# Earlier first-layer weight loading and splitting in two pieces, with reordered group transposes, table evacuation and first-layer waits, in a hand-synchronised DLRM tower kernel

A Trainium2 kernel in raw Bass, reviewed for correctness before it was run.

## The reference

~~~python
import numpy as np
import jax
import jax.numpy as jnp
def _softmax(x, axis=-1):
    return jax.nn.softmax(x, axis=axis)
def _gelu(x):
    return jax.nn.gelu(x, approximate=True)
def _silu(x):
    return jax.nn.silu(x)
def _sigmoid(x):
    return jax.nn.sigmoid(x)
def _layernorm(x, axis=-1, eps=1e-05):
    m = jnp.mean(x, axis=axis, keepdims=True)
    v = jnp.var(x, axis=axis, keepdims=True)
    return (x - m) / jnp.sqrt(v + eps)
def _scatter_add(tgt, idx, src, axis=0):
    return tgt.at[idx].add(src)
def _segment_sum(src, seg, n):
    return jax.ops.segment_sum(src, seg, n)
kernel_name = 'mk_dlrm_tower_d1_rec_r8_eaf02a'
def setup_inputs(seed: int=0):
    np.random.seed(seed)
    _w = jnp.asarray
    def _rec_inputs():
        import jax
        import jax.numpy as jnp
        _tk = jax.random.key(seed)
        ids = jnp.stack([jax.random.randint(jax.random.fold_in(_tk, 200 + f), (512,), 0, v, jnp.int32) for f, v in enumerate([125000, 1250, 1250, 12500, 1250, 12500, 12500, 1000, 1250, 1250, 12500, 1250, 12500, 12500, 1000, 12500, 1250, 1000, 1250, 1000, 1000, 12500, 1000, 1000, 1000, 1000])], axis=1)
        tbl_0 = 0.05 * jax.random.normal(jax.random.fold_in(_tk, 500 + 0), (125000, 128), jnp.float32)
        tbl_1 = 0.05 * jax.random.normal(jax.random.fold_in(_tk, 500 + 1), (1250, 128), jnp.float32)
        tbl_2 = 0.05 * jax.random.normal(jax.random.fold_in(_tk, 500 + 2), (1250, 128), jnp.float32)
        tbl_3 = 0.05 * jax.random.normal(jax.random.fold_in(_tk, 500 + 3), (12500, 128), jnp.float32)
        tbl_4 = 0.05 * jax.random.normal(jax.random.fold_in(_tk, 500 + 4), (1250, 128), jnp.float32)
        tbl_5 = 0.05 * jax.random.normal(jax.random.fold_in(_tk, 500 + 5), (12500, 128), jnp.float32)
        tbl_6 = 0.05 * jax.random.normal(jax.random.fold_in(_tk, 500 + 6), (12500, 128), jnp.float32)
        tbl_7 = 0.05 * jax.random.normal(jax.random.fold_in(_tk, 500 + 7), (1000, 128), jnp.float32)
        tbl_8 = 0.05 * jax.random.normal(jax.random.fold_in(_tk, 500 + 8), (1250, 128), jnp.float32)
        tbl_9 = 0.05 * jax.random.normal(jax.random.fold_in(_tk, 500 + 9), (1250, 128), jnp.float32)
        tbl_10 = 0.05 * jax.random.normal(jax.random.fold_in(_tk, 500 + 10), (12500, 128), jnp.float32)
        tbl_11 = 0.05 * jax.random.normal(jax.random.fold_in(_tk, 500 + 11), (1250, 128), jnp.float32)
        tbl_12 = 0.05 * jax.random.normal(jax.random.fold_in(_tk, 500 + 12), (12500, 128), jnp.float32)
        tbl_13 = 0.05 * jax.random.normal(jax.random.fold_in(_tk, 500 + 13), (12500, 128), jnp.float32)
        tbl_14 = 0.05 * jax.random.normal(jax.random.fold_in(_tk, 500 + 14), (1000, 128), jnp.float32)
        tbl_15 = 0.05 * jax.random.normal(jax.random.fold_in(_tk, 500 + 15), (12500, 128), jnp.float32)
        tbl_16 = 0.05 * jax.random.normal(jax.random.fold_in(_tk, 500 + 16), (1250, 128), jnp.float32)
        tbl_17 = 0.05 * jax.random.normal(jax.random.fold_in(_tk, 500 + 17), (1000, 128), jnp.float32)
        tbl_18 = 0.05 * jax.random.normal(jax.random.fold_in(_tk, 500 + 18), (1250, 128), jnp.float32)
        tbl_19 = 0.05 * jax.random.normal(jax.random.fold_in(_tk, 500 + 19), (1000, 128), jnp.float32)
        tbl_20 = 0.05 * jax.random.normal(jax.random.fold_in(_tk, 500 + 20), (1000, 128), jnp.float32)
        tbl_21 = 0.05 * jax.random.normal(jax.random.fold_in(_tk, 500 + 21), (12500, 128), jnp.float32)
        tbl_22 = 0.05 * jax.random.normal(jax.random.fold_in(_tk, 500 + 22), (1000, 128), jnp.float32)
        tbl_23 = 0.05 * jax.random.normal(jax.random.fold_in(_tk, 500 + 23), (1000, 128), jnp.float32)
        tbl_24 = 0.05 * jax.random.normal(jax.random.fold_in(_tk, 500 + 24), (1000, 128), jnp.float32)
        tbl_25 = 0.05 * jax.random.normal(jax.random.fold_in(_tk, 500 + 25), (1000, 128), jnp.float32)
        _rk = jax.random.fold_in(_tk, 7)
        r_dense_features = -0.000520686 + 1.00062 * jax.random.normal(jax.random.fold_in(_rk, 101), (512, 128), jnp.float32)
        W_top1 = 0.0405887 * jax.random.normal(jax.random.fold_in(_tk, 801), (607, 512), jnp.float32)
        W_top2 = 0.0441942 * jax.random.normal(jax.random.fold_in(_tk, 802), (512, 256), jnp.float32)
        W_top3 = 0.0625 * jax.random.normal(jax.random.fold_in(_tk, 803), (256, 1), jnp.float32)
        b_top1 = jnp.zeros((512,), jnp.float32)
        b_top2 = jnp.zeros((256,), jnp.float32)
        return (r_dense_features, ids, tbl_0, tbl_1, tbl_2, tbl_3, tbl_4, tbl_5, tbl_6, tbl_7, tbl_8, tbl_9, tbl_10, tbl_11, tbl_12, tbl_13, tbl_14, tbl_15, tbl_16, tbl_17, tbl_18, tbl_19, tbl_20, tbl_21, tbl_22, tbl_23, tbl_24, tbl_25, W_top1, b_top1, W_top2, b_top2, W_top3)
    r_dense_features, ids, tbl_0, tbl_1, tbl_2, tbl_3, tbl_4, tbl_5, tbl_6, tbl_7, tbl_8, tbl_9, tbl_10, tbl_11, tbl_12, tbl_13, tbl_14, tbl_15, tbl_16, tbl_17, tbl_18, tbl_19, tbl_20, tbl_21, tbl_22, tbl_23, tbl_24, tbl_25, W_top1, b_top1, W_top2, b_top2, W_top3 = _rec_inputs()
    def _L0_rec_setup():
        import jax, jax.numpy as jnp
        import numpy as np
        NUM_SPARSE = 26
        EMBED_DIM = 128
        BATCH = 2048
        key = jax.random.key(seed)
        k1, k2 = jax.random.split(key)
        dense_features = jax.random.normal(k1, (BATCH, EMBED_DIM), dtype=jnp.float32)
        sparse_features = jax.random.normal(k2, (BATCH, NUM_SPARSE, EMBED_DIM), dtype=jnp.float32)
        return {'dense_features': dense_features, 'sparse_features': sparse_features}
    _L0_rec_all = _L0_rec_setup()
    _L0_rec_in = {k: v for k, v in _L0_rec_all.items() if k in ()}
    del _L0_rec_all
    return {'r_dense_features': r_dense_features, 'ids': ids, 'tbl_0': tbl_0, 'tbl_1': tbl_1, 'tbl_2': tbl_2, 'tbl_3': tbl_3, 'tbl_4': tbl_4, 'tbl_5': tbl_5, 'tbl_6': tbl_6, 'tbl_7': tbl_7, 'tbl_8': tbl_8, 'tbl_9': tbl_9, 'tbl_10': tbl_10, 'tbl_11': tbl_11, 'tbl_12': tbl_12, 'tbl_13': tbl_13, 'tbl_14': tbl_14, 'tbl_15': tbl_15, 'tbl_16': tbl_16, 'tbl_17': tbl_17, 'tbl_18': tbl_18, 'tbl_19': tbl_19, 'tbl_20': tbl_20, 'tbl_21': tbl_21, 'tbl_22': tbl_22, 'tbl_23': tbl_23, 'tbl_24': tbl_24, 'tbl_25': tbl_25, 'W_top1': W_top1, 'b_top1': b_top1, 'W_top2': W_top2, 'b_top2': b_top2, 'W_top3': W_top3}
def reference(r_dense_features, ids, tbl_0, tbl_1, tbl_2, tbl_3, tbl_4, tbl_5, tbl_6, tbl_7, tbl_8, tbl_9, tbl_10, tbl_11, tbl_12, tbl_13, tbl_14, tbl_15, tbl_16, tbl_17, tbl_18, tbl_19, tbl_20, tbl_21, tbl_22, tbl_23, tbl_24, tbl_25, W_top1, b_top1, W_top2, b_top2, W_top3):
    import jax
    import jax.numpy as jnp
    def _L0_rec_ref(dense_features, sparse_features):
        import jax, jax.numpy as jnp
        import numpy as np
        NUM_SPARSE = 26
        EMBED_DIM = 128
        BATCH = 2048
        F = NUM_SPARSE + 1
        combined = jnp.concatenate([dense_features[:, None, :], sparse_features], axis=1)
        interactions = jnp.einsum('bfd,bgd->bfg', combined, combined)
        iu, ju = jnp.triu_indices(F, k=1)
        interactions_flat = interactions[:, iu, ju]
        return jnp.concatenate([dense_features, interactions_flat], axis=1)
    e = jnp.stack([tbl_0[ids[:, 0]], tbl_1[ids[:, 1]], tbl_2[ids[:, 2]], tbl_3[ids[:, 3]], tbl_4[ids[:, 4]], tbl_5[ids[:, 5]], tbl_6[ids[:, 6]], tbl_7[ids[:, 7]], tbl_8[ids[:, 8]], tbl_9[ids[:, 9]], tbl_10[ids[:, 10]], tbl_11[ids[:, 11]], tbl_12[ids[:, 12]], tbl_13[ids[:, 13]], tbl_14[ids[:, 14]], tbl_15[ids[:, 15]], tbl_16[ids[:, 16]], tbl_17[ids[:, 17]], tbl_18[ids[:, 18]], tbl_19[ids[:, 19]], tbl_20[ids[:, 20]], tbl_21[ids[:, 21]], tbl_22[ids[:, 22]], tbl_23[ids[:, 23]], tbl_24[ids[:, 24]], tbl_25[ids[:, 25]]], axis=1)
    z = _L0_rec_ref(r_dense_features, e)
    z = z.reshape(z.shape[0], -1)
    h = jnp.concatenate([z, r_dense_features], axis=1)
    h = jnp.maximum(h @ W_top1 + b_top1, 0.0)
    h = jnp.maximum(h @ W_top2 + b_top2, 0.0)
    y = h @ W_top3
    return y
_drawn_inputs = setup_inputs
def setup_inputs(seed=0):
    import zlib
    import numpy as np
    out = dict(_drawn_inputs(seed))
    spreads = {'b_top1': (0.0, 0.1), 'b_top2': (0.0, 0.1)}
    factors = {}
    for name, (base, spread) in spreads.items():
        noise = np.random.default_rng([zlib.crc32(name.encode()), seed]).standard_normal(out[name].shape)
        drawn = base * np.exp(spread * noise) if base else spread * noise
        out[name] = jnp.asarray(drawn.astype(out[name].dtype))
    for name, factor in factors.items():
        out[name] = (out[name] * factor).astype(out[name].dtype)
    return out
~~~

## The kernel before

This version passed the check below.

~~~python
import concourse.bass as bass
from concourse import mybir
from contextlib import ExitStack
BATCH = 512
D = 128
P = 128
ROWS = [125000, 1250, 1250, 12500, 1250, 12500, 12500, 1000, 1250, 1250, 12500, 1250, 12500,
        12500, 1000, 12500, 1250, 1000, 1250, 1000, 1000, 12500, 1000, 1000, 1000, 1000]
NUM_SPARSE = len(ROWS)
F = NUM_SPARSE + 1
H1, H2 = 512, 256
NT = BATCH // P
ONE_HOT = [7, 14, 17, 19, 20, 22, 23, 24]
GATHERED = [i for i in range(NUM_SPARSE) if i not in ONE_HOT]
ORDER = [0] + [i + 1 for i in ONE_HOT + GATHERED]
G0 = 1 + len(ONE_HOT)
KR = 125
C = ROWS[ONE_HOT[0]] // KR
GROUPS = [GATHERED[i:i + 4] for i in range(0, len(GATHERED), 4)]
NG = len(GATHERED)
AFTER_QUARTER = [[[0, 1], [2], [3, 4], []], [[0], [1], [2], [3]]]
Q = 32
SLOTS = 6
FOLDED = F - 1 - P // Q * SLOTS
G1 = 1 + FOLDED
NQ = 4
QS = P // NQ
PAIR = 2 * P
PARTS = SLOTS + 1
TABLE_RING = 3
SPLIT_RING = 3
OH_RING = 6
W1_ORDER = [SLOTS] + list(range(SLOTS))
ACT_CHUNKS = [[C - 1] if k % 2 == 0 else [3, C - 1] for k in range(len(ONE_HOT))]
def made_by_act(k, c):
    return sum(map(len, ACT_CHUNKS[:k])) + len([i for i in ACT_CHUNKS[k] if i < c])
def made_by_dve(k, c):
    return C * k + c - made_by_act(k, c)
def pair_rows():
    row = D
    for a in range(F):
        for b in range(a + 1, F):
            f, g = sorted((ORDER.index(a), ORDER.index(b)))
            if g < G1:
                yield F + f, g - 1, row
            else:
                yield Q * ((g - G1) // SLOTS) + f, (g - G1) % SLOTS, row
            row += 1
def dlrm_tower(nc, dense_t, idx_dram, oh_ids, tables, w1_dram, wd_dram, b1_dram, w2_dram, b2_dram, w3_dram, out):
    fp32 = mybir.dt.float32
    f32r = mybir.dt.float32r
    i32 = mybir.dt.int32
    ALU = mybir.AluOpType
    ACT = mybir.ActivationFunctionType
    ctx = ExitStack()
    with ctx:
        def sb(name, shape, dt=fp32):
            return ctx.enter_context(nc.sbuf_tensor(name, shape, dt))
        def sem(name):
            return ctx.enter_context(nc.semaphore(name))
        idx = sb("idx", [P, NT, NUM_SPARSE], i32)
        rows = sb("rows", [P, 2, NG, D])
        space = sb("space", [P, PARTS * H1])
        table = space[:, 0:TABLE_RING * C * D].rearrange("p (r n) -> p r n", r=TABLE_RING)
        w1 = space[:, :].rearrange("p (c n) -> p c n", c=PARTS)
        table_hi = sb("table_hi", [P, SPLIT_RING, C * D], f32r)
        table_lo = sb("table_lo", [P, SPLIT_RING, C * D], f32r)
        ids_all = sb("ids_all", [P, TABLE_RING, BATCH], i32)
        square = sb("square", [P, BATCH])
        one = sb("one", [P, 1])
        one_hot = sb("one_hot", [P, OH_RING, BATCH], f32r)
        row_no_i = sb("row_no_i", [P, C], i32)
        row_no = sb("row_no", [P, C])
        minus_row_no = sb("minus_row_no", [P, C])
        ident = sb("ident", [P, P])
        e_t = sb("e_t", [D, BATCH, Q])
        dense = sb("dense", [D, BATCH])
        dense_hi = sb("dense_hi", [D, BATCH], f32r)
        dense_lo = sb("dense_lo", [D, BATCH], f32r)
        z = sb("z", [P, SLOTS, P])
        z_hi = sb("z_hi", [P, SLOTS, PAIR], f32r)
        z_lo = sb("z_lo", [P, SLOTS, PAIR], f32r)
        w1_hi = sb("w1_hi", [P, PARTS, H1], f32r)
        w1_lo = sb("w1_lo", [P, PARTS, H1], f32r)
        w2 = sb("w2", [P, H1 // P, H2])
        w3 = sb("w3", [P, H2 // P])
        b1 = sb("b1", [P, H1 // P])
        b2 = sb("b2", [P, H2 // P])
        h1 = sb("h1", [P, H1 // P, PAIR])
        h2 = square[:, :].rearrange("p (m b) -> p m b", m=H2 // P)
        y = sb("y", [1, BATCH])
        ps = ctx.enter_context(nc.psum_tensor("ps", [P, 8 * 512], fp32))
        bank = ps[:, :].rearrange("p (k n) -> p k n", k=8)
        gram = ps[:, :].rearrange("p (k t n) -> p k t n", k=4, n=P)
        l1_bank = [4, 5, 0, 1]
        idx_in = sem("idx_in")
        dense_in = sem("dense_in")
        ids_in = [sem(f"ids_in{i}") for i in range(TABLE_RING)]
        table_in = [[sem(f"table_in{i}_{h}") for h in range(2)] for i in range(TABLE_RING)]
        w_in = sem("w_in")
        wd_in = sem("wd_in")
        w1_in = sem("w1_in")
        rows_in = [[sem(f"rows_in{t}_{q}") for q in range(len(GROUPS))] for t in range(NT)]
        cleared = sem("cleared")
        ident_ready = sem("ident_ready")
        iota_ready = sem("iota_ready")
        row_no_ready = sem("row_no_ready")
        pad_ready = sem("pad_ready")
        z_cleared = sem("z_cleared")
        copies_ready = sem("copies_ready")
        folded_act = sem("folded_act")
        folded_dve = sem("folded_dve")
        dense_ready = sem("dense_ready")
        dense_hi_ready = sem("dense_hi_ready")
        dense_lo_ready = sem("dense_lo_ready")
        w1_summed = sem("w1_summed")
        w1_hi_ready = sem("w1_hi_ready")
        w1_lo_ready = sem("w1_lo_ready")
        hi_ready = sem("hi_ready")
        lo_ready = sem("lo_ready")
        squared = sem("squared")
        one_hot_dve = sem("one_hot_dve")
        one_hot_act = sem("one_hot_act")
        one_hot_used = sem("one_hot_used")
        transposed = sem("transposed")
        table_kept = sem("table_kept")
        kept_act = sem("kept_act")
        kept_dve = sem("kept_dve")
        gram_done = sem("gram_done")
        z_act = sem("z_act")
        z_dve = sem("z_dve")
        z_hi_ready = sem("z_hi_ready")
        z_lo_ready = sem("z_lo_ready")
        h1_done = sem("h1_done")
        h1_act = sem("h1_act")
        h1_dve = sem("h1_dve")
        h2_done = sem("h2_done")
        h2_act = sem("h2_act")
        h2_dve = sem("h2_dve")
        y_done = sem("y_done")
        y_kept = sem("y_kept")
        stored = sem("stored")
        def half_cols(h):
            return slice(h * C // 2 * D, (h + 1) * C // 2 * D)
        def wait_groups(eng, n):
            eng.wait_ge(kept_act, (n + 1) // 2)
            if n >= 2:
                eng.wait_ge(kept_dve, n // 2)
        def group_places(t, q):
            f = G0 + 4 * q
            return e_t[:, t * P:(t + 1) * P, f:f + len(GROUPS[q])].rearrange("p b f -> p f b")
        def group_bank(t, q):
            k = q if t == 0 else 6 + (t * len(GROUPS) + q) % 2
            return bank[:, k, 0:P * len(GROUPS[q])].rearrange("p (f b) -> p f b", b=P)
        def take_interactions(copy, eng, folded, t, q, quadrants):
            i = NQ * t + q
            two_banks = gram[:, i % (2 * NQ) % 3, :, :]
            def take(s, j, rows, g0, n):
                b0 = QS * q + s
                return copy(z[Q * j:Q * j + rows, 0:n, b0:b0 + QS - 3:4].rearrange("p c t -> p t c"),
                            two_banks[Q * s:Q * s + rows, :, F * s + g0:F * s + g0 + n])
            for s in quadrants:
                take(s, 0, Q, 1, FOLDED).then_inc(folded, 1)
            for s in quadrants:
                for j in range(1, 4):
                    take(s, j, Q, G1 + SLOTS * j, SLOTS)
            if i == 0:
                eng.wait_ge(z_cleared, 1)
            eng.wait_ge(folded, len(quadrants) * (i + 1))
            for s in quadrants:
                last = take(s, 0, F, G1, SLOTS)
            return last
        def z_cols(t, q):
            b0 = QS * q
            return slice(b0, b0 + QS), slice(t % 2 * P + b0, t % 2 * P + b0 + QS)
        block = ctx.enter_context(nc.Block())
        @block.sync
        def _(sp):
            sp.dma_start(idx[:], idx_dram).then_inc(idx_in, 16)
            for k, f in enumerate(ONE_HOT):
                slot = k % TABLE_RING
                src = tables[f].rearrange("(p c) d -> p (c d)", p=KR)
                if k >= TABLE_RING:
                    sp.wait_ge(one_hot_dve, made_by_dve(k - TABLE_RING + 1, 0))
                    sp.wait_ge(one_hot_act, made_by_act(k - TABLE_RING + 1, 0))
                sp.dma_start(ids_all[:, slot, :], oh_ids[k:k + 1, :].partition_broadcast(P)).then_inc(ids_in[slot], 16)
                if k >= TABLE_RING:
                    sp.wait_ge(hi_ready, 2 * (k - TABLE_RING + 1))
                    sp.wait_ge(lo_ready, 2 * (k - TABLE_RING + 1))
                for h in range(2):
                    cols = half_cols(h)
                    sp.dma_start(table[0:112, slot, cols], src[0:112, cols]).then_inc(table_in[slot][h], 16)
                    sp.dma_start(table[112:KR, slot, cols], src[112:KR, cols]).then_inc(table_in[slot][h], 16)
                if k == 0:
                    sp.dma_start(dense[:], dense_t).then_inc(dense_in, 16)
            sp.dma_start(w2[:], w2_dram).then_inc(w_in, 16)
            sp.dma_start(w3[:], w3_dram).then_inc(w_in, 16)
            sp.dma_start(b1[:], b1_dram).then_inc(w_in, 16)
            sp.dma_start(b2[:], b2_dram).then_inc(w_in, 16)
            sp.dma_start(w1[:, SLOTS, :], wd_dram[0]).then_inc(wd_in, 16)
            sp.dma_start(h1[:, 0:2, :].rearrange("p n b -> p (n b)"), wd_dram[1]).then_inc(wd_in, 16)
            sp.wait_ge(hi_ready, 2 * len(ONE_HOT))
            sp.wait_ge(lo_ready, 2 * len(ONE_HOT))
            sp.dma_start(w1[:, 0:SLOTS, :], w1_dram).then_inc(w1_in, 16)
            sp.wait_ge(y_kept, NT // 2)
            sp.dma_start(out, y[:]).then_inc(stored, 16)
            sp.wait_ge(stored, 16)
        @block.gpsimd
        def _(pool):
            nc.gpsimd.iota(row_no_i[:], pattern=[[1, C]], base=0, channel_multiplier=C).then_inc(iota_ready, 1)
            nc.gpsimd.memset(ident[:], 0.0).then_inc(cleared, 1)
            pool.wait_ge(cleared, 1)
            nc.gpsimd.affine_select(out=ident[:], in_=ident[:], compare_op=ALU.not_equal, fill=1.0, base=0,
                                    pattern=[[-1, P]], channel_multiplier=1).then_inc(ident_ready, 1)
            pool.wait_ge(idx_in, 16)
            for t in range(NT):
                for n, f in enumerate(GATHERED):
                    if t >= 2 and n % 4 == 0:
                        pool.wait_ge(transposed, (t - 2) * len(GROUPS) + n // 4 + 1)
                    nc.gpsimd.indirect_dma_start(
                        out=rows[:, t % 2, n, :], out_offset=None, in_=tables[f],
                        in_offset=bass.IndirectOffsetOnAxis(ap=idx[:, t, f:f + 1], axis=0),
                    ).then_inc(rows_in[t][n // 4], 16)
        @block.vector
        def _(dve):
            nc.vector.memset(e_t[:, :, F + FOLDED:Q], 0.0).then_inc(pad_ready, 1)
            nc.vector.memset(z[0:Q, FOLDED:SLOTS, :], 0.0).then_inc(z_cleared, 1)
            dve.wait_ge(iota_ready, 1)
            nc.vector.tensor_copy(row_no[:], row_no_i[:]).then_inc(row_no_ready, 1)
            nc.vector.tensor_scalar(minus_row_no[:], row_no_i[:], -1.0, None, ALU.mult).then_inc(row_no_ready, 1)
            nc.vector.memset(one[:], 1.0).then_inc(row_no_ready, 1)
            dve.wait_ge(row_no_ready, 3)
            def table_rest(k, h):
                cols = half_cols(h)
                dve.wait_ge(hi_ready, 2 * k + h + 1)
                if k >= SPLIT_RING:
                    dve.wait_ge(one_hot_used, C * (k - SPLIT_RING + 1))
                nc.vector.tensor_tensor(table_lo[0:KR, k % SPLIT_RING, cols], table[0:KR, k % TABLE_RING, cols],
                                        table_hi[0:KR, k % SPLIT_RING, cols].bitcast(fp32), ALU.subtract
                                        ).then_inc(lo_ready, 1)
            for k in range(len(ONE_HOT)):
                for c in range(C):
                    if k == 0 and c == 2:
                        table_rest(0, 0)
                    if c == 3:
                        table_rest(k, 1)
                    if c == C - 1 and k + 1 < len(ONE_HOT):
                        table_rest(k + 1, 0)
                    if c in ACT_CHUNKS[k]:
                        continue
                    if c == 0:
                        dve.wait_ge(ids_in[k % TABLE_RING], 16 * (k // TABLE_RING + 1))
                    n = C * k + c
                    if n >= OH_RING:
                        dve.wait_ge(one_hot_used, n - OH_RING + 1)
                    nc.vector.tensor_scalar(one_hot[0:KR, n % OH_RING, :], ids_all[0:KR, k % TABLE_RING, :],
                                            row_no[0:KR, c:c + 1], None, ALU.is_equal).then_inc(one_hot_dve, 1)
            def keep_groups(t, qs):
                for q in qs:
                    n = t * len(GROUPS) + q
                    if n % 2:
                        dve.wait_ge(transposed, n + 1)
                        nc.vector.tensor_copy(group_places(t, q), group_bank(t, q)).then_inc(kept_dve, 1)
            def z_rest(i):
                cols, pair_cols = z_cols(i // NQ, i % NQ)
                dve.wait_ge(z_hi_ready, i + 1)
                nc.vector.tensor_tensor(z_lo[:, :, pair_cols], z[:, :, cols], z_hi[:, :, pair_cols].bitcast(fp32),
                                        ALU.subtract).then_inc(z_lo_ready, 1)
            keep_groups(0, range(len(GROUPS)))
            dve.wait_ge(dense_hi_ready, 1)
            nc.vector.tensor_tensor(dense_lo[:], dense[:], dense_hi[:].bitcast(fp32), ALU.subtract
                                    ).then_inc(dense_lo_ready, 1)
            dve.wait_ge(wd_in, 32)
            nc.vector.tensor_tensor(w1[:, SLOTS, :], w1[:, SLOTS, :], h1[:, 0:2, :].rearrange("p n b -> p (n b)"),
                                    ALU.add).then_inc(w1_summed, 1)
            for t in range(NT):
                for q in range(NQ):
                    i = NQ * t + q
                    dve.wait_ge(gram_done, i + 1)
                    if i >= NQ:
                        dve.wait_ge(z_hi_ready, i - NQ + 1)
                        dve.wait_ge(z_lo_ready, i - NQ + 1)
                    take_interactions(nc.vector.tensor_copy, dve, folded_dve, t, q, (0, 1)).then_inc(z_dve, 1)
                    if t < NT - 1:
                        keep_groups(t + 1, AFTER_QUARTER[t % 2][q])
                    if q or t % 2:
                        z_rest(i - 1)
                    if q == NQ - 1 and t % 2:
                        z_rest(i)
                    if i < PARTS:
                        c = W1_ORDER[i]
                        dve.wait_ge(w1_hi_ready, i + 1)
                        nc.vector.tensor_tensor(w1_lo[:, c, :], w1[:, c, :], w1_hi[:, c, :].bitcast(fp32),
                                                ALU.subtract).then_inc(w1_lo_ready, 1)
                if t % 2 == 0:
                    continue
                u = t // 2
                if u == 0:
                    dve.wait_ge(w_in, 16 * 4)
                for n in (1, 3):
                    dve.wait_ge(h1_done, 4 * u + n + 1)
                    nc.vector.tensor_scalar(h1[:, n, :], bank[:, l1_bank[n], 0:PAIR], b1[:, n:n + 1], 0.0,
                                            ALU.add, ALU.max).then_inc(h1_dve, 1)
                if t < NT - 1:
                    keep_groups(t + 1, range(4, len(GROUPS)))
                dve.wait_ge(h2_done, 2 * u + 2)
                nc.vector.tensor_scalar(h2[:, 1, :], bank[:, 3, 0:PAIR], b2[:, 1:2], 0.0, ALU.add, ALU.max
                                        ).then_inc(h2_dve, 1)
        @block.scalar
        def _(act):
            def keep_table(k):
                act.wait_ge(one_hot_used, C * (k + 1))
                nc.scalar.copy(e_t[:, :, 1 + k], bank[:, 6 + k % 2, :]).then_inc(table_kept, 1)
            def round_table(k, h):
                cols = half_cols(h)
                act.wait_ge(table_in[k % TABLE_RING][h], 32 * (k // TABLE_RING + 1))
                if k >= SPLIT_RING:
                    act.wait_ge(one_hot_used, C * (k - SPLIT_RING + 1))
                nc.scalar.copy(table_hi[0:KR, k % SPLIT_RING, cols], table[0:KR, k % TABLE_RING, cols]
                               ).then_inc(hi_ready, 1)
            def make_one_hot(k, c, half):
                made = made_by_act(k, c)
                if c == ACT_CHUNKS[k][0]:
                    act.wait_ge(ids_in[k % TABLE_RING], 16 * (k // TABLE_RING + 1))
                if made:
                    act.wait_ge(one_hot_act, made)
                nc.scalar.activation(square[0:KR, :], ids_all[0:KR, k % TABLE_RING, :], ACT.Square,
                                     bias=minus_row_no[0:KR, c:c + 1]).then_inc(squared, 1)
                if k + 1 < len(ONE_HOT):
                    for h in half:
                        round_table(k + 1, h)
                n = C * k + c
                if n >= OH_RING:
                    act.wait_ge(one_hot_used, n - OH_RING + 1)
                act.wait_ge(squared, made + 1)
                nc.scalar.activation(one_hot[0:KR, n % OH_RING, :], square[0:KR, :], ACT.Relu,
                                     bias=one[0:KR, :], scale=-2.0).then_inc(one_hot_act, 1)
            round_table(0, 0)
            round_table(0, 1)
            act.wait_ge(row_no_ready, 3)
            for k in range(len(ONE_HOT)):
                halves = [[0, 1]] if len(ACT_CHUNKS[k]) == 1 else [[0], [1]]
                for c, half in zip(ACT_CHUNKS[k], halves):
                    make_one_hot(k, c, half)
                if k >= 1:
                    keep_table(k - 1)
                if k == 2:
                    act.wait_ge(dense_in, 16)
                    nc.scalar.copy(e_t[:, :, 0], dense[:]).then_inc(dense_ready, 1)
                    nc.scalar.copy(e_t[:, :, F], dense[:]).then_inc(copies_ready, 1)
                if k == 4:
                    nc.scalar.copy(dense_hi[:], dense[:]).then_inc(dense_hi_ready, 1)
                    act.wait_ge(table_kept, 1)
                    nc.scalar.copy(e_t[:, :, F + 1], e_t[:, :, 1]).then_inc(copies_ready, 1)
            keep_table(len(ONE_HOT) - 1)
            def keep_groups(t, qs):
                for q in qs:
                    n = t * len(GROUPS) + q
                    if n % 2 == 0:
                        act.wait_ge(transposed, n + 1)
                        nc.scalar.copy(group_places(t, q), group_bank(t, q)).then_inc(kept_act, 1)
            keep_groups(0, range(len(GROUPS)))
            def round_weights(i):
                if i == 0:
                    act.wait_ge(w1_summed, 1)
                if i == 1:
                    act.wait_ge(w1_in, 16)
                c = W1_ORDER[i]
                nc.scalar.copy(w1_hi[:, c, :], w1[:, c, :]).then_inc(w1_hi_ready, 1)
            round_weights(0)
            for t in range(NT):
                for q in range(NQ):
                    i = NQ * t + q
                    act.wait_ge(gram_done, i + 1)
                    if i >= NQ:
                        act.wait_ge(z_hi_ready, i - NQ + 1)
                        act.wait_ge(z_lo_ready, i - NQ + 1)
                    take_interactions(nc.scalar.copy, act, folded_act, t, q, (2, 3)).then_inc(z_act, 1)
                    if t < NT - 1:
                        keep_groups(t + 1, AFTER_QUARTER[t % 2][q])
                    if i + 1 < PARTS:
                        round_weights(i + 1)
                    cols, pair_cols = z_cols(t, q)
                    act.wait_ge(z_act, i + 1)
                    act.wait_ge(z_dve, i + 1)
                    nc.scalar.copy(z_hi[:, :, pair_cols], z[:, :, cols]).then_inc(z_hi_ready, 1)
                if t % 2 == 0:
                    continue
                u = t // 2
                if u == 0:
                    act.wait_ge(w_in, 16 * 4)
                for n in (0, 2):
                    act.wait_ge(h1_done, 4 * u + n + 1)
                    nc.scalar.activation(h1[:, n, :], bank[:, l1_bank[n], 0:PAIR], ACT.Relu, bias=b1[:, n:n + 1]
                                         ).then_inc(h1_act, 1)
                if t < NT - 1:
                    keep_groups(t + 1, range(4, len(GROUPS)))
                act.wait_ge(h2_done, 2 * u + 1)
                nc.scalar.activation(h2[:, 0, :], bank[:, 2, 0:PAIR], ACT.Relu, bias=b2[:, 0:1]).then_inc(h2_act, 1)
                act.wait_ge(y_done, u + 1)
                nc.scalar.copy(y[:, u * PAIR:(u + 1) * PAIR], bank[0:1, 2, PAIR:2 * PAIR]).then_inc(y_kept, 1)
        @block.tensor
        def _(pe):
            def transpose_groups(t, qs):
                for q in qs:
                    n = t * len(GROUPS) + q
                    pe.wait_ge(rows_in[t][q], 16 * len(GROUPS[q]))
                    if t == 1 and q < 2:
                        pe.wait_ge(table_kept, len(ONE_HOT))
                    elif t:
                        wait_groups(pe, n - 1)
                    for i in range(len(GROUPS[q])):
                        last = nc.tensor.transpose(group_bank(t, q)[:, i, :], rows[:, t % 2, 4 * q + i, :], ident[:])
                    last.then_inc(transposed, 1)
            pe.wait_ge(ident_ready, 1)
            n = 0
            for k in range(len(ONE_HOT)):
                if k >= 2:
                    pe.wait_ge(table_kept, k - 1)
                for c in range(C):
                    if c in (0, C // 2):
                        pe.wait_ge(hi_ready, 2 * k + int(c > 0) + 1)
                        pe.wait_ge(lo_ready, 2 * k + int(c > 0) + 1)
                    if c in ACT_CHUNKS[k]:
                        pe.wait_ge(one_hot_act, made_by_act(k, c) + 1)
                    else:
                        pe.wait_ge(one_hot_dve, made_by_dve(k, c) + 1)
                    rows_c = slice(c * D, (c + 1) * D)
                    nc.tensor.matmul(bank[:, 6 + k % 2, :], table_hi[0:KR, k % SPLIT_RING, rows_c],
                                     one_hot[0:KR, n % OH_RING, :], start=c == 0, stop=False)
                    nc.tensor.matmul(bank[:, 6 + k % 2, :], table_lo[0:KR, k % SPLIT_RING, rows_c],
                                     one_hot[0:KR, n % OH_RING, :], start=False, stop=c == C - 1
                                     ).then_inc(one_hot_used, 1)
                    n += 1
                q = k - len(ONE_HOT) + len(GROUPS)
                if q >= 0:
                    transpose_groups(0, [q])
            for t in range(NT):
                u = t // 2
                wait_groups(pe, (t + 1) * len(GROUPS))
                if t == 0:
                    pe.wait_ge(pad_ready, 1)
                    pe.wait_ge(dense_ready, 1)
                    pe.wait_ge(copies_ready, FOLDED)
                for q in range(NQ):
                    i = t % 2 * NQ + q
                    if i >= 3:
                        pe.wait_ge(z_act, NQ * t + q - 2)
                        pe.wait_ge(z_dve, NQ * t + q - 2)
                    elif i == 1 and u:
                        pe.wait_ge(y_kept, u)
                    for g in range(QS // 4):
                        b0 = t * P + q * QS + 4 * g
                        last = nc.tensor.matmul(gram[:, i % 3, g, 0:4 * F],
                                                e_t[:, b0:b0 + 4, :].rearrange("p s f -> p (s f)"),
                                                e_t[:, b0:b0 + 4, 0:F], start=True, stop=True)
                    last.then_inc(gram_done, 1)
                    if t < NT - 1:
                        transpose_groups(t + 1, AFTER_QUARTER[t % 2][q])
                if t % 2 == 0:
                    continue
                cols = slice(u * PAIR, (u + 1) * PAIR)
                def layer1(n, weights, part, x, start=False, stop=False):
                    return nc.tensor.matmul(bank[:, l1_bank[n], 0:PAIR], weights[:, part, n * P:(n + 1) * P], x,
                                            start=start, stop=stop)
                if u == 0:
                    pe.wait_ge(dense_lo_ready, 1)
                    pe.wait_ge(w1_hi_ready, 1)
                    pe.wait_ge(w1_lo_ready, 1)
                pe.wait_ge(z_act, NQ * t + 3)
                pe.wait_ge(z_dve, NQ * t + 3)
                for n in range(H1 // P):
                    layer1(n, w1_hi, SLOTS, dense_hi[:, cols], start=True)
                    layer1(n, w1_hi, SLOTS, dense_lo[:, cols])
                    layer1(n, w1_lo, SLOTS, dense_hi[:, cols])
                if u == 0:
                    pe.wait_ge(w1_hi_ready, PARTS)
                    pe.wait_ge(w1_lo_ready, PARTS)
                pe.wait_ge(z_hi_ready, NQ * (t + 1))
                for n in range(H1 // P):
                    for c in range(SLOTS):
                        layer1(n, w1_hi, c, z_hi[:, c, :])
                        layer1(n, w1_lo, c, z_hi[:, c, :])
                    if n == 0:
                        pe.wait_ge(z_lo_ready, NQ * (t + 1))
                    for c in range(SLOTS):
                        last = layer1(n, w1_hi, c, z_lo[:, c, :], stop=c == SLOTS - 1)
                    last.then_inc(h1_done, 1)
                if t < NT - 1:
                    transpose_groups(t + 1, range(4, len(GROUPS)))
                for m in range(H2 // P):
                    for n in range(H1 // P):
                        if m == 0:
                            if n % 2 == 0:
                                pe.wait_ge(h1_act, 2 * u + n // 2 + 1)
                            else:
                                pe.wait_ge(h1_dve, 2 * u + n // 2 + 1)
                        last = nc.tensor.matmul(bank[:, 2 + m, 0:PAIR], w2[:, n, m * P:(m + 1) * P], h1[:, n, :],
                                                start=n == 0, stop=n == H1 // P - 1)
                    last.then_inc(h2_done, 1)
                y_row = bank[0:1, 2, PAIR:2 * PAIR]
                pe.wait_ge(h2_act, u + 1)
                nc.tensor.matmul(y_row, w3[:, 0:1], h2[:, 0, :], start=True, stop=False)
                pe.wait_ge(h2_dve, u + 1)
                nc.tensor.matmul(y_row, w3[:, 1:2], h2[:, 1, :], start=False, stop=True).then_inc(y_done, 1)
def kernel(**inputs):
    import numpy as np
    import concourse.bacc as bacc
    from concourse.bass_utils import run_bass_kernel_spmd
    ids = np.asarray(inputs["ids"])
    w1 = np.asarray(inputs["W_top1"])
    pairs = D + F * (F - 1) // 2
    w1_laid = np.zeros((P, SLOTS, H1), w1.dtype)
    for p, c, row in pair_rows():
        w1_laid[p, c] = w1[row]
    laid_out = {
        "dense_t": np.asarray(inputs["r_dense_features"]).T,
        "idx": ids.reshape(NT, P, NUM_SPARSE).transpose(1, 0, 2),
        "oh_ids": ids.T[ONE_HOT],
        "w1": w1_laid,
        "wd": np.stack([w1[0:D], w1[pairs:pairs + D]]),
        "b1": np.asarray(inputs["b_top1"]).reshape(H1 // P, P).T,
        "w2": np.asarray(inputs["W_top2"]).reshape(H1 // P, P, H2).transpose(1, 0, 2),
        "b2": np.asarray(inputs["b_top2"]).reshape(H2 // P, P).T,
        "w3": np.asarray(inputs["W_top3"]).reshape(H2 // P, P).T,
    }
    laid_out.update({f"tbl_{i}": inputs[f"tbl_{i}"] for i in range(NUM_SPARSE)})
    nc = bacc.Bacc("TRN2", target_bir_lowering=False, num_devices=1)
    arrays, dram = {}, {}
    for name, a in laid_out.items():
        a = np.ascontiguousarray(a)
        arrays[f"in_{name}"] = a
        dram[name] = nc.dram_tensor(f"in_{name}", a.shape, mybir.dt.from_np(a.dtype), kind="ExternalInput").ap()
    out = nc.dram_tensor("out_y", (1, BATCH), mybir.dt.float32, kind="ExternalOutput").ap()
    dlrm_tower(nc, dram["dense_t"], dram["idx"], dram["oh_ids"], [dram[f"tbl_{i}"] for i in range(NUM_SPARSE)],
               dram["w1"], dram["wd"], dram["b1"], dram["w2"], dram["b2"], dram["w3"], out)
    result = run_bass_kernel_spmd(nc, [arrays], core_ids=[0])
    return result.results[0]["out_y"].reshape(BATCH, 1)
~~~

## The change

The first-layer weights share SBUF with the ring of one-hot tables. The change loads the two weight parts over the first free ring slot as soon as its last table has been split, and rounds and splits them before the interaction loop, leaving four parts for inside it. TensorE transposes each gathered group of the first batch tile before a table's matmuls instead of after, so ScalarE can keep those groups while the last table is still accumulating. The wait for the kept tables moves in front of the first Gram matmul, and the first layer starts its first two output banks one quarter earlier.

~~~diff
--- before.py
+++ after.py
@@ -29,9 +29,11 @@
 PARTS = SLOTS + 1
 TABLE_RING = 3
 SPLIT_RING = 3
 OH_RING = 6
-W1_ORDER = [SLOTS] + list(range(SLOTS))
+EARLY = list(range(len(ONE_HOT) % TABLE_RING * C * D // H1, (len(ONE_HOT) % TABLE_RING + 1) * C * D // H1))
+LATE = [c for c in range(SLOTS) if c not in EARLY]
+W1_ORDER = [SLOTS] + EARLY + LATE
 ACT_CHUNKS = [[C - 1] if k % 2 == 0 else [3, C - 1] for k in range(len(ONE_HOT))]
 def made_by_act(k, c):
     return sum(map(len, ACT_CHUNKS[:k])) + len([i for i in ACT_CHUNKS[k] if i < c])
 def made_by_dve(k, c):
@@ -98,9 +100,10 @@
         ids_in = [sem(f"ids_in{i}") for i in range(TABLE_RING)]
         table_in = [[sem(f"table_in{i}_{h}") for h in range(2)] for i in range(TABLE_RING)]
         w_in = sem("w_in")
         wd_in = sem("wd_in")
-        w1_in = sem("w1_in")
+        w1_early = sem("w1_early")
+        w1_late = sem("w1_late")
         rows_in = [[sem(f"rows_in{t}_{q}") for q in range(len(GROUPS))] for t in range(NT)]
         cleared = sem("cleared")
         ident_ready = sem("ident_ready")
         iota_ready = sem("iota_ready")
@@ -198,11 +201,14 @@
             sp.dma_start(b1[:], b1_dram).then_inc(w_in, 16)
             sp.dma_start(b2[:], b2_dram).then_inc(w_in, 16)
             sp.dma_start(w1[:, SLOTS, :], wd_dram[0]).then_inc(wd_in, 16)
             sp.dma_start(h1[:, 0:2, :].rearrange("p n b -> p (n b)"), wd_dram[1]).then_inc(wd_in, 16)
+            sp.wait_ge(hi_ready, 2 * (len(ONE_HOT) - 2))
+            sp.wait_ge(lo_ready, 2 * (len(ONE_HOT) - 2))
+            sp.dma_start(w1[:, EARLY[0]:EARLY[-1] + 1, :], w1_dram[:, EARLY[0]:EARLY[-1] + 1, :]).then_inc(w1_early, 16)
             sp.wait_ge(hi_ready, 2 * len(ONE_HOT))
             sp.wait_ge(lo_ready, 2 * len(ONE_HOT))
-            sp.dma_start(w1[:, 0:SLOTS, :], w1_dram).then_inc(w1_in, 16)
+            sp.dma_start(w1[:, LATE[0]:LATE[-1] + 1, :], w1_dram[:, LATE[0]:LATE[-1] + 1, :]).then_inc(w1_late, 16)
             sp.wait_ge(y_kept, NT // 2)
             sp.dma_start(out, y[:]).then_inc(stored, 16)
             sp.wait_ge(stored, 16)
         @block.gpsimd
@@ -272,8 +278,15 @@
                                     ).then_inc(dense_lo_ready, 1)
             dve.wait_ge(wd_in, 32)
             nc.vector.tensor_tensor(w1[:, SLOTS, :], w1[:, SLOTS, :], h1[:, 0:2, :].rearrange("p n b -> p (n b)"),
                                     ALU.add).then_inc(w1_summed, 1)
+            def weights_rest(i):
+                c = W1_ORDER[i]
+                dve.wait_ge(w1_hi_ready, i + 1)
+                nc.vector.tensor_tensor(w1_lo[:, c, :], w1[:, c, :], w1_hi[:, c, :].bitcast(fp32),
+                                        ALU.subtract).then_inc(w1_lo_ready, 1)
+            for i in range(1 + len(EARLY)):
+                weights_rest(i)
             for t in range(NT):
                 for q in range(NQ):
                     i = NQ * t + q
                     dve.wait_ge(gram_done, i + 1)
@@ -286,13 +299,10 @@
                     if q or t % 2:
                         z_rest(i - 1)
                     if q == NQ - 1 and t % 2:
                         z_rest(i)
-                    if i < PARTS:
-                        c = W1_ORDER[i]
-                        dve.wait_ge(w1_hi_ready, i + 1)
-                        nc.vector.tensor_tensor(w1_lo[:, c, :], w1[:, c, :], w1_hi[:, c, :].bitcast(fp32),
-                                                ALU.subtract).then_inc(w1_lo_ready, 1)
+                    if 1 <= i < PARTS - len(EARLY):
+                        weights_rest(i + len(EARLY))
                 if t % 2 == 0:
                     continue
                 u = t // 2
                 if u == 0:
@@ -351,24 +361,27 @@
                 if k == 4:
                     nc.scalar.copy(dense_hi[:], dense[:]).then_inc(dense_hi_ready, 1)
                     act.wait_ge(table_kept, 1)
                     nc.scalar.copy(e_t[:, :, F + 1], e_t[:, :, 1]).then_inc(copies_ready, 1)
-            keep_table(len(ONE_HOT) - 1)
             def keep_groups(t, qs):
                 for q in qs:
                     n = t * len(GROUPS) + q
                     if n % 2 == 0:
                         act.wait_ge(transposed, n + 1)
                         nc.scalar.copy(group_places(t, q), group_bank(t, q)).then_inc(kept_act, 1)
             keep_groups(0, range(len(GROUPS)))
+            keep_table(len(ONE_HOT) - 1)
             def round_weights(i):
                 if i == 0:
                     act.wait_ge(w1_summed, 1)
                 if i == 1:
-                    act.wait_ge(w1_in, 16)
+                    act.wait_ge(w1_early, 16)
+                if i == 1 + len(EARLY):
+                    act.wait_ge(w1_late, 16)
                 c = W1_ORDER[i]
                 nc.scalar.copy(w1_hi[:, c, :], w1[:, c, :]).then_inc(w1_hi_ready, 1)
-            round_weights(0)
+            for i in range(1 + len(EARLY)):
+                round_weights(i)
             for t in range(NT):
                 for q in range(NQ):
                     i = NQ * t + q
                     act.wait_ge(gram_done, i + 1)
@@ -377,10 +390,10 @@
                         act.wait_ge(z_lo_ready, i - NQ + 1)
                     take_interactions(nc.scalar.copy, act, folded_act, t, q, (2, 3)).then_inc(z_act, 1)
                     if t < NT - 1:
                         keep_groups(t + 1, AFTER_QUARTER[t % 2][q])
-                    if i + 1 < PARTS:
-                        round_weights(i + 1)
+                    if i + 1 + len(EARLY) < PARTS:
+                        round_weights(i + 1 + len(EARLY))
                     cols, pair_cols = z_cols(t, q)
                     act.wait_ge(z_act, i + 1)
                     act.wait_ge(z_dve, i + 1)
                     nc.scalar.copy(z_hi[:, :, pair_cols], z[:, :, cols]).then_inc(z_hi_ready, 1)
@@ -404,18 +417,19 @@
             def transpose_groups(t, qs):
                 for q in qs:
                     n = t * len(GROUPS) + q
                     pe.wait_ge(rows_in[t][q], 16 * len(GROUPS[q]))
-                    if t == 1 and q < 2:
-                        pe.wait_ge(table_kept, len(ONE_HOT))
-                    elif t:
+                    if n >= len(GROUPS) + 2:
                         wait_groups(pe, n - 1)
                     for i in range(len(GROUPS[q])):
                         last = nc.tensor.transpose(group_bank(t, q)[:, i, :], rows[:, t % 2, 4 * q + i, :], ident[:])
                     last.then_inc(transposed, 1)
             pe.wait_ge(ident_ready, 1)
             n = 0
             for k in range(len(ONE_HOT)):
+                q = k - len(ONE_HOT) + len(GROUPS)
+                if q >= 0:
+                    transpose_groups(0, [q])
                 if k >= 2:
                     pe.wait_ge(table_kept, k - 1)
                 for c in range(C):
                     if c in (0, C // 2):
@@ -431,18 +445,16 @@
                     nc.tensor.matmul(bank[:, 6 + k % 2, :], table_lo[0:KR, k % SPLIT_RING, rows_c],
                                      one_hot[0:KR, n % OH_RING, :], start=False, stop=c == C - 1
                                      ).then_inc(one_hot_used, 1)
                     n += 1
-                q = k - len(ONE_HOT) + len(GROUPS)
-                if q >= 0:
-                    transpose_groups(0, [q])
             for t in range(NT):
                 u = t // 2
                 wait_groups(pe, (t + 1) * len(GROUPS))
                 if t == 0:
                     pe.wait_ge(pad_ready, 1)
                     pe.wait_ge(dense_ready, 1)
                     pe.wait_ge(copies_ready, FOLDED)
+                    pe.wait_ge(table_kept, len(ONE_HOT))
                 for q in range(NQ):
                     i = t % 2 * NQ + q
                     if i >= 3:
                         pe.wait_ge(z_act, NQ * t + q - 2)
@@ -466,11 +478,12 @@
                 if u == 0:
                     pe.wait_ge(dense_lo_ready, 1)
                     pe.wait_ge(w1_hi_ready, 1)
                     pe.wait_ge(w1_lo_ready, 1)
-                pe.wait_ge(z_act, NQ * t + 3)
-                pe.wait_ge(z_dve, NQ * t + 3)
                 for n in range(H1 // P):
+                    if n % 2 == 0:
+                        pe.wait_ge(z_act, NQ * t + 2 + n // 2)
+                        pe.wait_ge(z_dve, NQ * t + 2 + n // 2)
                     layer1(n, w1_hi, SLOTS, dense_hi[:, cols], start=True)
                     layer1(n, w1_hi, SLOTS, dense_lo[:, cols])
                     layer1(n, w1_lo, SLOTS, dense_hi[:, cols])
                 if u == 0:
~~~

## The check

The check is the build for the chip, then a run in the instruction-level simulator with its race detector on. The run must end, and the outputs must be finite and agree with the reference within bounds. The ways it can end:

A. it passes
B. a data race: two accesses to the same memory (SBUF, PSUM or DRAM) that nothing orders, a PSUM bank conflict among them
C. a semaphore race: a wait that different increments can meet, or an increment or clear that is not ordered with a wait and can change what the wait sees
D. deadlock or hang: instructions wait on each other for ever, whether the build finds the cycle, the simulator stops, or the run times out
E. NaN or inf turns up in an output or on the way
F. wrong values: finite, but they differ from the reference by more than the check allows
G. a read of memory that was never written or still holds another tile's data, or an access out of bounds
H. the build refuses the kernel: no space, an operand or instruction that the hardware rules do not allow, or a check of the builder such as low-precision accumulation
I. the chip stops the program with an error

## The review, before the run

**Weights over the table ring.** `C` is 8, so each ring slot is 1024 columns, or two `w1` parts: slot 0 holds parts 0 and 1, slot 1 holds 2 and 3, slot 2 holds 4 and 5.
- `EARLY` is range(2·1024//512, 3·1024//512) = [4, 5], which is slot 2. Its last table is k = 5, because tables 6 and 7 go to slots 0 and 1.
- `sp.wait_ge(hi_ready, 2 * (len(ONE_HOT) - 2))` and its `lo_ready` twin wait for 12. Each counter rises on one engine only, two per table and in table order, so 12 means both halves of tables 0 to 5 have been read.
- `LATE` is [0, 1, 2, 3] and still waits for 16. `LATE[0]:LATE[-1] + 1` is contiguous and does not touch 4 and 5. Part 6 lies outside the ring.
- Each new DMA semaphore has one DMA and one threshold, 16.

**Split counts.** `W1_ORDER` is [6, 4, 5, 0, 1, 2, 3].
- ScalarE runs `round_weights` 0..2 before the loop, then 3..6 at i = 0..3, which makes 7. It waits for `w1_early` at 1 and `w1_late` at 3, just where those parts begin.
- VectorE runs `weights_rest` 0..2, then 3..6 at i = 1..4, which also makes 7. TensorE waits for `PARTS` = 7.
- Index i+2 on VectorE at trip i was rounded by ScalarE at trip i−1, ahead of the `z_hi` copy that `z_rest(i - 1)` already needs. No cycle arises.
- Before the loop, `round_weights(0)` needs `w1_summed`, which VectorE issues before its first `weights_rest`.

**Transposes before the table matmuls.** Group q = k−3 runs at k = 3..7 into banks 0..4, while tables use banks 6 and 7. These banks have no earlier user, and no accumulation group is split. The only waits are `ident_ready` and `rows_in[0][q]`; Pool does not wait on TensorE for tiles 0 and 1.

**ScalarE order.** `keep_groups(0, ...)` now precedes `keep_table(7)`.
- It needs `transposed` ≥ 5, reached at the start of TensorE's k = 7, before the matmuls of table 7.
- Those matmuls need `table_kept` ≥ 6, given by `keep_table(5)` in ScalarE's k = 6 trip.
- Chunk 63 needs `one_hot_used` ≥ 58, which TensorE reaches from chunks already made. This closes without a circle.

**Tables read by the Gram matmuls.** `kept_act` ≥ 3 no longer implies that `keep_table(7)` has finished. The new `pe.wait_ge(table_kept, len(ONE_HOT))` stands before the first Gram matmul and orders the reads of `e_t[:, :, 8]`.

The same wait covers groups n = 5 and 6, which write banks 7 and 6 without a wait of their own. They are issued after the first Gram quarter. From n = 7, `wait_groups(pe, n - 1)` holds: n = 7 reuses bank 7 after `kept_dve` ≥ 3, which includes n = 5.

**First-layer banks.** This place deserves the least trust, because a wait was lowered. `l1_bank` is [4, 5, 0, 1]. For odd t the local index i is 4..7, and i % 3 is 1, 2, 0, 1, so the Gram quarters use banks 2/3, 4/5, 0/1, 2/3.
- n = 0, 1 write banks 4/5, last read by quarter 1, and wait for 4t+2.
- n = 2, 3 write banks 0/1, last read by quarter 2, and wait for 4t+3.
- Both `z_act` and `z_dve` are waited on, so all four partition quadrants are released. Quarter 3 reads banks 2/3, which this phase does not write.
- The second layer in banks 2/3 follows `z_hi_ready` ≥ 4(t+1), which ScalarE reaches only after both takes of quarter 3.

**Checked and unchanged.** The `square`/`h2` alias, `h1` as staging for `wd_dram[1]`, the `y_kept` reuse of banks 2/3 and the Pool row ring keep their ordering. Weight parts move only in processing order, so values and numerics are the same. Every Gram column is written: 27 and 28 by the copies, 29..31 by the memset. Shapes of the sliced DMAs match, [128, 2, 512] and [128, 4, 512]. One extra semaphore is far from the limit.

Chances: A 93%, B 3%, C 0.5%, D 1.5%, E 0.3%, F 0.7%, G 0.5%, H 0.4%, I 0.1%.

Forecast: A

## The result

The version passed the check.

## An earlier try

An earlier version of this change read memory that it had not written, or went out of bounds:

~~~text
RuntimeError: Attempt to read data for sbuf tensor e_t (id: 19) accessed memory that's partially uninitialized
~~~

From that version to this one:

~~~diff
--- before.py
+++ after.py
@@ -202,6 +202,8 @@
             sp.dma_start(b2[:], b2_dram).then_inc(w_in, 16)
             sp.dma_start(w1[:, SLOTS, :], wd_dram[0]).then_inc(wd_in, 16)
             sp.dma_start(h1[:, 0:2, :].rearrange("p n b -> p (n b)"), wd_dram[1]).then_inc(wd_in, 16)
+            sp.wait_ge(hi_ready, 2 * (len(ONE_HOT) - 2))
+            sp.wait_ge(lo_ready, 2 * (len(ONE_HOT) - 2))
             sp.dma_start(w1[:, EARLY[0]:EARLY[-1] + 1, :], w1_dram[:, EARLY[0]:EARLY[-1] + 1, :]).then_inc(w1_early, 16)
             sp.wait_ge(hi_ready, 2 * len(ONE_HOT))
             sp.wait_ge(lo_ready, 2 * len(ONE_HOT))
@@ -416,9 +418,7 @@
                 for q in qs:
                     n = t * len(GROUPS) + q
                     pe.wait_ge(rows_in[t][q], 16 * len(GROUPS[q]))
-                    if t == 1 and q < 2:
-                        pe.wait_ge(table_kept, len(ONE_HOT))
-                    elif t:
+                    if n >= len(GROUPS) + 2:
                         wait_groups(pe, n - 1)
                     for i in range(len(GROUPS[q])):
                         last = nc.tensor.transpose(group_bank(t, q)[:, i, :], rows[:, t % 2, 4 * q + i, :], ident[:])
@@ -453,6 +453,7 @@
                     pe.wait_ge(pad_ready, 1)
                     pe.wait_ge(dense_ready, 1)
                     pe.wait_ge(copies_ready, FOLDED)
+                    pe.wait_ge(table_kept, len(ONE_HOT))
                 for q in range(NQ):
                     i = t % 2 * NQ + q
                     if i >= 3:
~~~

## Which parts matter

Each of these was run through the same check:

- the change without its part at lines 435 to 473 (from `q = k - len(ONE_HOT) + len(GROUPS)`) of the kernel before: failed with a data race ("RaceCondition: Single-core race (core 0) / WRITE(rows) without proper synchronization with prior op READ(rows) which is PE instruction #69, but this WRITE is only synchronized with PE instructions through #52. The current op is SDMA packets on SWDGE queue 0 (qPoolDynamic) engines 0,1,2,3,4,5,6,7,8,9,10,11,12,13,14,15 (#36 on engine 0). / Prior Instruction I-1390 :  PE Matmult wait:S[rows_in0_0]>=64 out=[dt.float32@ps_set:[[4096, 128], [1, 128]]] in=[dt.float32@ident_set:[[128, 128], [1, 128]], dt.float32@rows_set:[[4608, 128], [1, 128]]] start_tensor_cal")

## Why

**Gram reads of `e_t`.** Column 8 of `e_t` is written by `keep_table(7)`. In the kernel before, that copy stood ahead of `keep_groups(0, range(len(GROUPS)))` on ScalarE, so `kept_act` ≥ 3 in `wait_groups` also covered it. The change swaps the two, and that cover is gone.

The earlier try already had the swap. TensorE asked for `table_kept` ≥ 8 only in `transpose_groups` for t = 1, which is first called after the first Gram quarter has been issued. The simulator refused a read of `e_t` as "partially uninitialized". The message names no column, but tables 0 to 6 are kept before `keep_groups(0, ...)`, and the other columns have their own waits, so column 8 is what remains. The present version puts `pe.wait_ge(table_kept, len(ONE_HOT))` before the first quarter.

The same wait frees banks 7 and 6 for n = 5 and 6. That is why `if n >= len(GROUPS) + 2:` may skip them.

**Transposes moved, not added.** Group q of tile 0 is now transposed at the start of trip k = q + 3, and the old call after the matmuls is deleted. The run without the part from line 435 kept both calls, so each group of tile 0 was transposed twice and `transposed` rose twice per group.

Pool's wait at t = 2, group 0, is `transposed` ≥ 1, which the first call alone then meets. The numbers in the message fit. Trips k = 0..2 issue 48 matmuls and group 0 four transposes, which makes 52. Sixteen matmuls of k = 3 follow, and the second transpose of group 0 starts at 69. The race was a write of `rows` ordered only through #52, against a read at #69. With one call per group the count means what Pool takes it to mean.

**Early weights over slot 2.** Parts 4 and 5 cover columns 2048 to 3071 of `space`, which is ring slot 2. Table 5 was its last user. The sync engine's last wait inside its table loop, at k = 7, is 2·(7−3+1) = 10, which covers tables 0 to 4 only. The added waits for 12 on `hi_ready` and `lo_ready` cover both halves of table 5.

The earlier try lacked them, so its copy could overwrite a table not yet split. That run stopped with the `e_t` error. Whether the overwrite would have been reported is not run.

**First-layer banks.** The Gram quarters of an odd tile use banks 2/3, 4/5, 0/1 and 2/3. Output banks 4/5 wait for 4t+2, after quarter 1 has been taken. Banks 0/1 wait for 4t+3, after quarter 2. A threshold one lower would let `start=True` write a pair that ScalarE or VectorE may still be reading. That is not run on its own. The part left out held these lines too, but its race came from the doubled transposes and says nothing about them.

**Split counts.** Seven parts are rounded and seven are subtracted, in the one order of `W1_ORDER`. The waits on `w1_early` and `w1_late` stand at indices 1 and 3, where those parts begin.

**Not settled.** The pass shows that this simulated run is ordered and its values agree. No run isolates the wait for 12, the lowered first-layer waits or the split order, and none shows that the change saves time.

## On a chip

The Trainium skill's page "PSUM — Partial Sum Buffer" says that two engines on one bank and quadrant at once raise an error on the chip, so the lowered first-layer waits matter there as well. By the code they still keep Gram reads and first-layer writes of a bank apart. Nothing shown is a run on a chip, so its float32r rounding and the gain in time stay open.

## The review in hindsight

The forecast of A was right. The deciding step was noticing that "`kept_act` ≥ 3 no longer implies that `keep_table(7)` has finished" and finding the new wait in front of the first Gram matmul. The earlier try lacked that wait and failed on a read of `e_t`, which the missing wait explains.

The count of 12 for slot 2 was also worked out, and the earlier try lacked that wait.

The place named as deserving the least trust was the first-layer banks. The arithmetic there holds, but no run tests it alone; the two failures shown lie at the order of table keeping and at the moved transposes. On the latter, the review checked that Pool does not wait on TensorE for tiles 0 and 1. It did not write out Pool's `transposed` waits for tiles 2 and 3, which rest on each group of tiles 0 and 1 being transposed once. The diff shows the old call deleted, so the conclusion stands.

## What to carry to other kernels

When two copies on one engine swap places, look for waits elsewhere that covered the first copy only because it came before the second, and give it a wait of its own ahead of the first read on each engine that uses its output, and ahead of the first overwrite of what it reads. When a call that increments a semaphore moves, check that the old call is gone: a doubled increment can let a waiter through before the use it waits for has finished. When a buffer is loaded over a ring slot, compare the issuing engine's waits with the counts that all the readers of the slot's last contents need.
